# A change to a kernel

A Trainium2 kernel in raw Bass. Each change is traced through the code before it is run; then its result is given, and at the end why.

## The inputs

From the reference program:

~~~python
kernel_name = 'mk_cond_resid_d4_seqx_r4_4c448d'
~~~

The reference program's inputs, by name, type and shape:

~~~text
x: float32 [4, 512, 256]
itok_B_0_8: int32 [4]
itok_B_0_7: int32 [4]
itok_B_0_2: int32 [4]
L0_cond_W1: float32 [10, 256, 64]
L0_cond_b1: float32 [10, 64]
L0_cond_W2: float32 [10, 64, 256]
L0_cond_b2: float32 [10, 256]
L0_cond_gamma: float32 [10, 256]
L0_cond_beta: float32 [10, 256]
L1_cond_weight: float32 [8, 256, 256]
L1_cond_bias: float32 [8, 256]
L2_cond_expert_wi: float32 [4, 256, 1024]
L2_cond_expert_wo: float32 [4, 1024, 256]
L2_cond_share_wi: float32 [3, 256, 1024]
L2_cond_share_wo: float32 [3, 1024, 256]
L2_cond_gate_vecs: float32 [3, 4]
L2_cond_gate_w1: float32 [1024, 256]
L2_cond_gate_w2: float32 [256, 4]
L3_cond_W1: float32 [256, 64]
L3_cond_b1: float32 [64]
L3_cond_v: float32 [64]
~~~

## The kernel

This version passes the check below. Parts that the changes do not touch are left out, as marked.

~~~python
from contextlib import ExitStack
import concourse.bass as bass
from concourse import mybir
ALU = mybir.AluOpType
ACT = mybir.ActivationFunctionType
AX = mybir.AxisListType
F32 = mybir.dt.float32
F32R = mybir.dt.float32r
BF16 = mybir.dt.bfloat16
I32 = mybir.dt.int32
P = 128
NEG = -1e30
LN_EPS = 1e-5
GATE_TEMP = 0.1
class Steps:
    def __init__(self, sem, names, first=0):
        self.sem, self.names, self.first = sem, names.split(), first
    def at(self, i, name):
        return i * len(self.names) + (self.names.index(name) + 1 - self.first * len(self.names))
# ... lines 20 to 25 left out
):
    B, S, D = x.shape
    KD = D // P
    R = S // P
    A = L0_W1.shape[2]
    F = L2_share_wi.shape[2]
    CH = F // P
    NETS = 2 + L2_share_wi.shape[0]
    NG = NETS - 1
    SLOTS = NETS * CH
# ... lines 36 to 48 left out
    HB = 3
# ... lines 50 to 56 left out
    LATE_TSUM = SLOTS - CH
    HS = S // 2
    HALF0_END = SLOTS - CH // 2 - 1
    END_BASE, END_GATE = SLOTS // 2 + 2, HALF0_END + 2
    WARM_XT, WARM_SUBJ = 6, 3
    with ExitStack() as ctx:
        def sb(name, shape, dt=F32):
            return ctx.enter_context(nc.sbuf_tensor(name, shape, dt))
        def psum(name, shape):
            return ctx.enter_context(nc.psum_tensor(name, shape, F32))
        def sem(name):
            return ctx.enter_context(nc.semaphore(name))
# ... lines 69 to 71 left out
        ones = sb("ones", [P, P])
# ... lines 73 to 85 left out
        gate_prob = sb("gate_prob", [P, NT * NE])
        gv_max = sb("gv_max", [P, NT])
        gv_sum = sb("gv_sum", [P, NT])
        onehot = sb("onehot", [P, B, NT])
        pick = sb("pick", [P, B, NT])
        mix_done = sb("mix_done", [P, 1])
        NPAR = 6 + R
        par = sb("par", [P, B * NPAR])
        gate_w1 = sb("gate_w1", [P, NG * KD, D])
# ... lines 95 to 103 stand in the diff
        ONE_HI, ONE_LO = A, A + G
        w2b = sb("w2b", [ONE_HI + 1, D])
        w2, b2 = w2b[0:A], w2b
        w2_hi = sb("w2_hi", [2 * A, D], F32R)
        w2_lo = sb("w2_lo", [ONE_LO + 1, D], F32R)
        b1 = sb("b1", [A, 1])
        gamma = sb("gamma", [P, KD])
        beta = sb("beta", [P, KD])
        subj_w = sb("subj_w", [P, KD, D])
# ... lines 113 to 115 left out
        xbT = sb("xbT", [P, KD, S])
        hT = sb("hT", [A + 1, S])
        hT_hi = sb("hT_hi", [ONE_LO + 1, S], F32R)
        hT_both = sb("hT_both", [2 * A, S], F32R)
# ... lines 120 to 128 left out
        x1T = sb("x1T", [P, KD, S])
        next_x2T = sb("next_x2T", [P, KD, S])
        opT_hi = sb("opT_hi", [P, KD, S], F32R)
        opT_lo = sb("opT_lo", [P, KD, S], F32R)
        x2T_hi = sb("x2T_hi", [P, KD, S], F32R)
        x2T_lo = sb("x2T_lo", [P, KD, S], F32R)
        raw_wi = sb("raw_wi", [P, 2, KD, F // 2])
        raw_wo = sb("raw_wo", [P, 2, CH // 2, D])
# ... lines 137 to 140 left out
        hid_hi = sb("hid_hi", [P, HB, S], F32R)
        hid_lo = sb("hid_lo", [P, HB, S], F32R)
        netT = sb("netT", [P, NG, KD, S])
        x3T = sb("x3T", [P, KD, S])
# ... lines 145 to 148 left out
        gate_h = subj_w[:, :, 0:P]
# ... lines 150 to 153 left out
        gate_rec = sb("gate_rec", [P, 1])
        gates = sb("gates", [P, NG])
        attT = sb("attT", [A, S])
        att_split = sb("att_split", [2 * A, S], F32R)
        att_end = x1T[:, 0]
        v_columns = sb("v_columns", [P, 2])
        score_col = sb("score_col", [P, R])
# ... lines 161 to 164 left out
        VW = D + 2
        val_hi = sb("val_hi", [P, R, VW], F32R)
        val_lo = sb("val_lo", [P, R, VW], F32R)
        mask = sb("mask", [P, P], BF16)
# ... lines 169 to 184 left out
        tsum = sb("tsum", [P, VW], F32R)
# ... lines 186 to 207 left out
        ps_hid = psum("ps_hid", [P, HB, S])
        ps_net = psum("ps_net", [P, 3, S])
        ps_side = psum("ps_side", [P, 2, S])
        types_in, small_in, gate_in = sem("types_in"), sem("small_in"), sem("gate_in")
# ... lines 212 to 226 left out
        evac_act = Steps(sem("evac_act"), "g0 g1 g2 g3")
        evac_dve = Steps(sem("evac_dve"), "g0 g1 g2 g3")
        a_pe = Steps(sem("a_pe"), "hid adapt0 adapt1 y0 y1", 1)
        a_act = Steps(sem("a_act"), "xhi0 xhi1 hid_below hid_up subj_w_hi x1hi0 x1hi1", 1)
        a_dve = Steps(sem("a_dve"), "w1_hi xT0 xT1 xlo0 xlo1 w2_hi w2_up b2_hi b2_lo subj_wT hid_sum hid_hi hid_lo subj_w_lo sum0 sum1 stats sums mean var_eps "
                                    "norm turn0 turn1 xb0 xb1 x1T0 x1T1 x1lo0 x1lo1 x2T0 x2T1", 1)
        a_pool = Steps(sem("a_pool"), "w1_lo w2_lo rstd", 1)
        p_pe = Steps(sem("p_pe"), "xT0 xT1 hid0 adapt0 adapt1 hid1 adapt2 adapt3 subj_wT normT0 normT1 y0 y1")
        p_act = Steps(sem("p_act"), "xT0 xT1 hid0 xb0 hid1 xb1 norm0 subj_wT norm1")
        p_dve = Steps(sem("p_dve"), "stats0 sum1 stats1 aggr0 var_eps0 stats2 norm0 sum3 stats3 aggr1 var_eps1 x1T00 x1T01 norm1 x1T10 x1T11")
        p_pool = Steps(sem("p_pool"), "rstd0 shift0 rstd1 shift1")
        gate_sum = Steps(sem("gate_added"), "g0k0 g0k1 g1k0 g1k1 g2k0 g2k1 g3k0 g3k1")
        c_pe = Steps(sem("c_pe"), "gate_row att score_row tsum out0 out1 out2 out3")
        c_act = Steps(sem("c_act"), "gate_exp x3hi0 x3hi1 att_below att tile_exp wgt exp tsum_hi")
# ... lines 241 to 249 stand in the diff
        block = ctx.enter_context(nc.Block())
        def c_steps(i, final):
            return (e_pe, e_act, e_dve, 0) if final else (c_pe, c_act, c_dve, i)
        def score_banks(final):
            return (ps_side[:, 0, HS:S], ps_side[:, 1, 0:HS]) if final else (ps_side[:, 1],)
        def tsum_bank(final):
            return ps_net[0:3 * G, 0, 0:VW] if final else ps_side[:, 0, 0:D]
        def tile_cols(t):
            return slice(t * P, (t + 1) * P)
        def pair_to_split(q, last):
            if last and q >= SLOTS - CH - 1:
                return PAIRS - 2 + q - (SLOTS - CH - 1) if q <= SLOTS - CH else None
            return q // 2 + AHEAD - 1 if q % 2 == 0 else None
        def split_by_vector(b, p):
            return b == B - 1 and p >= PAIRS - 2
        def second_slots(q, last):
            if last and q >= SLOTS - CH // 2:
                return (q - 2, q - 1) if q == SLOTS - CH // 2 else (q - 1,)
            own = (q - LAG,) if q >= LAG else ()
            return own + (tuple(range(SLOTS - LAG, SLOTS)) if q == SLOTS - 1 else ())
        def ring(b, q):
            return (b * SLOTS + q) % HB
        def rows_half(h):
            return slice(h * HS, (h + 1) * HS)
        def chunks(q, last):
            if not (last and q >= SLOTS - CH):
                return [(q // 2, q % 2, slice(0, S), slice(0, S))]
            pair, rows = PAIRS - CH // 2 + q % (CH // 2), rows_half(int(q > HALF0_END))
            return [(pair, 0, rows, rows_half(0)), (pair, 1, rows, rows_half(1))]
# ... lines 279 to 284 left out
        def out_bank(t, mode):
            if mode == "late":
                return (ps_net[:, 1], ps_net[:, 2], ps_hid[:, 0], ps_hid[:, 1])[t][:, 0:VW]
            if mode == "final":
                return (ps_hid[:, 2], ps_side[:, 0], ps_side[:, 1], ps_net[:, 0])[t][:, 0:VW]
            return ps_side[:, t % 2, 0:VW]
        def adapted_bank(r):
            return (ps_net[:, 0], ps_net[:, 1], ps_hid[:, 0], ps_hid[:, 1])[r][:, 0:D]
        def side_by_side(weights):
            return weights[:, :, 0:A], weights[:, :, A:2 * A]
# ... lines 295 to 303 left out
        def _(sp):
            lang_row, subj_row, type_row = (a.rearrange("(o b) -> o b", o=1) for a in (lang_id, subj_id, type_id))
            def load_blocks(dst, src, sem):
                for k in range(KD):
                    for a in range(P // BK):
                        cols, part = slice(k * P + a * BK, k * P + (a + 1) * BK), slice(a * BK, (a + 1) * BK)
                        sp.dma_start(dst[part, k].rearrange("p (c e) -> p c e", e=BK),
                                     src[:, :, cols].rearrange("o (c j) e -> j (o c) e", j=BK)).then_inc(sem, 16)
            def place_rows(i):
                sp.wait_ge(c_dve.sem, c_dve.at(i, "row_blocks"))
                for a in range(P // BK):
                    for c in range(P // BK):
                        src = row_blocks[a * BK:(a + 1) * BK].rearrange("p (n s) -> p n s", s=P)[:, :, c * BK:(c + 1) * BK]
                        dst = x3_rows[c * BK:(c + 1) * BK].rearrange("p r (k d) -> p (r k) d", d=P)[:, :, a * BK:(a + 1) * BK]
                        sp.dma_start(dst, src).then_inc(rows_in, 16)
            def load_x(i):
                load_blocks(x_blocks, x[bass.ds(i, 1)], blocks_in)
                sp.dma_start(x_rows[:], x[bass.ds(i, 1)].rearrange("o (r p) d -> p (o r) d", p=P)).then_inc(x_in, 16)
            def load_params(i):
                lang = sp.value_load(lang_row[0:1, bass.ds(i, 1)], min_val=0, max_val=L0_W1.shape[0] - 1)
                la = bass.ds(lang, 1)
                with nc.allow_non_contiguous_dma(reason="a few vectors, one element to a partition"):
                    sp.dma_start(w1[:], L0_W1[la].rearrange("o (k p) a -> p (o k) a", p=P)).then_inc(w1_in, 16)
                    sp.dma_start(b1[:], L0_b1[la].rearrange("o a -> a o")).then_inc(b1_in, 16)
                    sp.dma_start(b2[ONE_HI:ONE_HI + 1], L0_b2[la]).then_inc(b2_in, 16)
                    sp.dma_start(w2[:], L0_W2[la].rearrange("o a d -> (o a) d")).then_inc(w2_in, 16)
                    sp.dma_start(beta[:], L0_beta[la].rearrange("o (k p) -> p (o k)", p=P)).then_inc(beta_in, 16)
                    sp.dma_start(gamma[:], L0_gamma[la].rearrange("o (k p) -> p (o k)", p=P)).then_inc(gamma_in, 16)
            def load_subject(i):
                subj = sp.value_load(subj_row[0:1, bass.ds(i, 1)], min_val=0, max_val=L1_weight.shape[0] - 1)
                su = bass.ds(subj, 1)
                if not (isinstance(i, int) and i == 0):
                    load_blocks(subj_blocks, L1_weight[su], subj_in)
                with nc.allow_non_contiguous_dma(reason="one element to a partition"):
                    sp.dma_start(subj_b[:], L1_bias[su].rearrange("o (k p) -> p (o k)", p=P)).then_inc(subj_b_in, 16)
            def load_resident():
# ... lines 340 to 346 stand in the diff
                sp.dma_start(gate_w2[:], L2_gate_w2.rearrange("(k p) g -> p k g", p=P)).then_inc(gate_in, 16)
            def load_gate():
                with nc.allow_non_contiguous_dma(reason="a small matrix, element by element into one row"):
                    for g in range(NG):
                        sp.dma_start(gate_w2_rows[0:1, g], L2_gate_w2[:, g:g + 1].rearrange("(o d) g -> o (d g)", o=1)).then_inc(gate_row_in, 16)
                sp.dma_start(gate_w1[:], L2_gate_w1.rearrange("(c p) d -> p c d", p=P)).then_inc(gate_in, 16)
            def load_half(b, h, kind):
                slot, net, part = h % 2, NET_AT[h // 2], h % 2
                if not (isinstance(b, int) and b == 0 and h < 2):
                    sp.wait_ge(w_lo_ready, b * PAIRS + HP * (h - 1))
# ... lines 357 to 362 left out
                sp.dma_start(raw_wi[:, slot], wi.rearrange("o (k p) f -> p (o k) f", p=P)).then_inc(raw_in[slot], 16)
                sp.dma_start(raw_wo[:, slot], wo.rearrange("o (c p) d -> p (o c) d", p=P)).then_inc(raw_in[slot], 16)
            def store(i, half):
                sp.wait_ge(c_dve.sem, c_dve.at(i, f"out{2 * half + 1}"))
                store_rows(sp, i, slice(2 * half, 2 * half + 2), out_rows)
            def batch(b, first, last):
                kind = None
                for h in range(HALVES):
                    if h == 2:
                        kind = sp.value_load(type_row[0:1, bass.ds(b, 1)], min_val=0, max_val=NT - 1)
                    if first and h == 1:
                        load_resident()
                        sp.wait_ge(raw_in[0], 32)
# ... lines 376 to 379 left out
                    if h == 3 and not last:
                        sp.wait_ge(x2_lo_ready, KD * (b + 1))
                        load_x(b + 1)
                    if first and 2 <= h < 2 + GATE_COPIES:
                        done = h - 2
                        if done:
                            sp.wait_ge(gate_rows_in, 16 * done)
                        else:
                            sp.wait_ge(gate_row_in, 16 * NG)
                        sp.dma_start(gate_w2_rows[1 << done:2 << done], gate_w2_rows[0:1 << done]).then_inc(gate_rows_in, 16)
# ... lines 390 to 404 left out
            sp.wait_ge(e_dve.sem, e_dve.at(0, "late1"))
            store_rows(sp, LATE, slice(0, 2), norm)
            sp.wait_ge(e_dve.sem, e_dve.at(0, "out1"))
            store_rows(sp, B - 1, slice(0, 2), out_rows)
            for t in (2, 3):
                sp.wait_ge(e_dve.sem, e_dve.at(0, f"out{t}"))
                store_rows(sp, B - 1, slice(t, t + 1), out_rows)
            sp.wait_ge(out_stored, 32 * B + 16)
        @block.tensor
        def _(pe):
            mm = nc.tensor.matmul
# ... lines 416 to 454 left out
            def stage_a(slot, i, after_c):
                if slot == A_SLOT["hid"]:
                    if after_c:
                        pe.wait_ge(c_dve.sem, c_dve.at(i - 2, "out3"))
# ... lines 459 to 461 left out
                    product_both(ps_side[:, 0], w1_st, (a_dve.sem, a_dve.at(i, "xlo1"))).then_inc(a_pe.sem, 1)
                if slot == A_SLOT["adapt"]:
                    for t in range(2):
# ... lines 465 to 468 left out
                        adapt_half(ps_side[:, t], t).then_inc(a_pe.sem, 1)
# ... lines 470 to 475 left out
            def prologue():
# ... lines 477 to 480 left out
                for h in range(2):
                    pe.wait_ge(x0_in[h], 16)
                    transpose_half(ps_side[:, h], x_rows, h).then_inc(p_pe.sem, 1)
# ... lines 484 to 488 left out
                transpose_subj(ps_net[:, 2]).then_inc(p_pe.sem, 1)
# ... lines 490 to 506 left out
            def adapted_rows(r):
# ... lines 508 to 516 left out
                mm(adapted_bank(r), hT[:, tile_cols(r)], w2b[:], start=(r % 2 == 1), stop=True).then_inc(p_pe.sem, 1)
            def normalised_rows(h):
# ... lines 519 to 521 left out
                transpose_half(ps_side[:, h], norm, h).then_inc(p_pe.sem, 1)
# ... lines 523 to 554 left out
            def transpose_rows(t, bank):
                for r in (2 * t, 2 * t + 1):
                    for k in range(KD):
                        c = (r % 2) * D + k * P
                        last = nc.tensor.transpose(bank[:, c:c + P], x3T[:, k, r * P:(r + 1) * P], ident[:])
                return last
            def stage_c(slot, i):
# ... lines 562 to 566 left out
                if slot == C_SLOT["att"]:
                    pe.wait_ge(att_w_ready, 2)
                    pe.wait_ge(c_act.sem, c_act.at(i, "x3hi1"))
                    product_both(ps_side[:, 0], att_w_st, (c_dve.sem, c_dve.at(i, "x3lo1"))).then_inc(c_pe.sem, 1)
                attention(slot, i, False)
            def score_row(slot, i):
                if slot == C_SLOT["scores"]:
                    row = score_banks(False)[0]
                    pe.wait_ge(c_dve.sem, c_dve.at(i, "att_lo"))
                    mm(row, ones_r[:], att_split[:], start=True, stop=True).then_inc(c_pe.sem, 1)
            def attention(slot, i, final):
                if slot == (LATE_TSUM if i == LATE else C_SLOT["tsum"]):
# ... lines 579 to 587 left out
            def pooled(tiles, i, mode):
                pe.wait_ge(c_dve.sem, c_dve.at(i, "tsum_lo"))
                for t in tiles:
                    if tiles[0] == 2 and mode == "loop":
                        pe.wait_ge(c_dve.sem, c_dve.at(i, f"out{t - 2}"))
                    mm(out_bank(t, mode), prob_hi[:, tile_cols(t)], val_hi[:, t], start=True, stop=False)
                    mm(out_bank(t, mode), prob_hi[:, tile_cols(t)], val_lo[:, t], start=False, stop=False)
                for t in tiles:
                    mm(out_bank(t, mode), prob_lo[:, tile_cols(t)], val_hi[:, t], start=False, stop=False)
                pe.wait_ge(c_dve.sem, c_dve.at(i, "wgt_lo"))
                for t in tiles:
                    mm(out_bank(t, mode), wgt_st[:, tile_cols(t)], tsum[:], start=False, stop=True).then_inc(c_pe.sem, 1)
            def last_gates(slot):
                if slot == END_GATE:
                    pe.wait_ge(c_dve.sem, c_dve.at(LATE, "tsum_lo"))
                    pe.wait_ge(gate_sum.sem, gate_sum.at(B - 1, "g3k1"))
                    gate_columns().then_inc(e_pe.sem, 1)
# ... lines 605 to 626 stand in the diff
                pooled((2, 3), LATE, "late")
                pe.wait_ge(e_dve.sem, e_dve.at(0, "ones"))
                pe.wait_ge(e_act.sem, e_act.at(0, "edge"))
                for t in range(R):
                    last = mm(tsum_bank(True), edge_diag[:, 3 * G * t:3 * G * (t + 1)], last_values[:, t], start=(t == 0), stop=(t == R - 1))
                last.then_inc(e_pe.sem, 1)
                for half in range(2):
                    last_pooled(half)
            def last_pooled(half):
                tiles = (2 * half, 2 * half + 1)
                pe.wait_ge(e_act.sem, e_act.at(0, f"exp{half}"))
                if half:
                    pe.wait_ge(e_dve.sem, e_dve.at(0, "max11"))
                for t in tiles:
                    mm(out_bank(t, "final"), prob[:, 1, tile_cols(t)], last_values[:, t], start=True, stop=False)
                pe.wait_ge(e_dve.sem, e_dve.at(0, "tsum_lo"))
                pe.wait_ge(e_pool.sem, e_pool.at(0, f"wgt_lo{half}"))
                for t in tiles:
                    mm(out_bank(t, "final"), wgt_st[0:3 * G, tile_cols(t)], tsum[0:3 * G], start=False, stop=True).then_inc(e_pe.sem, 1)
            def first_product(b, q, first, halved):
# ... lines 647 to 652 left out
                if not (first and q < HB):
                    pe.wait_ge(hid_lo_ready, b * SLOTS + q - HB + 1)
                for t, (pair, n, rows, cols) in enumerate(tiles):
                    w, c = pair % RING, slice(n * P, (n + 1) * P)
                    dst = ps_hid[:, ring(b, q), cols]
                    for k in range(KD):
                        if q == 0:
                            pe.wait_ge(x2_hi_ready, KD * b + k + 1)
                        mm(dst, wi_lo[:, w, k, c], x2T_hi[:, k, rows], start=(k == 0), stop=False)
                        mm(dst, wi_hi[:, w, k, c], x2T_hi[:, k, rows], start=False, stop=False)
                    for k in range(KD):
                        if q == 0:
                            pe.wait_ge(x2_lo_ready, KD * b + k + 1)
                        last = mm(dst, wi_hi[:, w, k, c], x2T_lo[:, k, rows], start=False, stop=(k == KD - 1))
# ... lines 667 to 675 left out
            def second_product_halved(b, q):
# ... lines 677 to 683 left out
                pe.wait_ge(hid_hi_ready, b * SLOTS + q + 1)
# ... lines 685 to 690 left out
                pe.wait_ge(hid_lo_ready, b * SLOTS + q + 1)
# ... lines 692 to 695 left out
            def second_product(b, q, first, halved):
# ... lines 697 to 700 left out
                pe.wait_ge(hid_hi_ready, b * SLOTS + q + 1)
# ... lines 702 to 708 left out
                pe.wait_ge(hid_lo_ready, b * SLOTS + q + 1)
# ... lines 710 to 737 left out
        def _(act):
            fn = nc.scalar.activation
            def stage_a(slot, i, after_c):
                if 0 <= slot - A_SLOT["xT"] < KD:
                    k = slot - A_SLOT["xT"]
                    act.wait_ge(a_dve.sem, a_dve.at(i, f"xT{k}"))
                    if after_c:
                        act.wait_ge(c_pe.sem, c_pe.at(i - 2, "att"))
                    fn(opT_hi[:, k], xT[:, k], ACT.Copy).then_inc(a_act.sem, 1)
                if slot == A_SLOT["hid"]:
                    act.wait_ge(a_pe.sem, a_pe.at(i, "hid"))
                    fn(hT[0:A], ps_side[A:P, 0], ACT.Copy).then_inc(a_act.sem, 1)
                if slot == A_SLOT["hid"] + 1:
                    act.wait_ge(a_dve.sem, a_dve.at(i, "hid_hi"))
                    fn(hT_both[0:A], f32(hT_hi[0:A]), ACT.Copy).then_inc(a_act.sem, 1)
                if slot == A_SLOT["subj_w"]:
                    act.wait_ge(a_dve.sem, a_dve.at(i, "subj_wT"))
                    fn(subj_wT_hi[:], subj_wT, ACT.Copy).then_inc(a_act.sem, 1)
                if slot == A_SLOT["x1_hi"]:
                    for k in range(KD):
                        act.wait_ge(a_dve.sem, a_dve.at(i, f"x1T{k}"))
                        fn(opT_hi[:, k], x1T[:, k], ACT.Copy).then_inc(a_act.sem, 1)
            def stage_c(slot, i):
                if slot == C_SLOT["logits"]:
                    act.wait_ge(c_dve.sem, c_dve.at(i, "gate_max"))
                    fn(gate_e[:], gate_logits[:], ACT.Exp, bias=neg_gmax[:], accum_out=gate_den[:]).then_inc(c_act.sem, 1)
                if slot == C_SLOT["x3_split"]:
                    for k in range(KD):
                        act.wait_ge(c_dve.sem, c_dve.at(i, f"comb{k}3"))
                        fn(opT_hi[:, k], x3T[:, k], ACT.Copy).then_inc(c_act.sem, 1)
                if slot == C_SLOT["att"]:
                    act.wait_ge(c_pe.sem, c_pe.at(i, "att"))
                    fn(attT[:], ps_side[A:P, 0], ACT.Copy).then_inc(c_act.sem, 1)
                if slot == C_SLOT["att"] + 1:
                    act.wait_ge(c_dve.sem, c_dve.at(i, "att_sum"))
                    fn(attT[:], attT[:], ACT.Tanh).then_inc(c_act.sem, 1)
                attention(slot, i, False)
            def attention(slot, i, final):
# ... lines 776 to 784 left out
                if slot == (LATE_TSUM if i == LATE else C_SLOT["tsum"]):
                    tile_sums_copy(c_pe, c_act, i, tsum[:, 0:D], False)
            def tile_exponentials(i):
                act.wait_ge(c_dve.sem, c_dve.at(i, "neg_top"))
                for t in range(R):
                    last = fn(tile_exp[:, tile_cols(t)], score_banks(False)[0][:, tile_cols(t)], ACT.Exp, bias=neg_top[:, t:t + 1],
# ... lines 791 to 795 left out
            def weight_exp(t, f):
                return fn(wgt[:, f, tile_cols(t)], max_row[:, tile_cols(t)], ACT.Exp, bias=w_bias[:, t:t + 1], scale=-1.0)
            def prob_exp(t, f):
                return fn(prob[:, f, tile_cols(t)], prob[:, f, tile_cols(t)], ACT.Exp, bias=score_col[:, t:t + 1])
            def tile_sums_copy(pe_s, act_s, n, dst, final):
                act.wait_ge(pe_s.sem, pe_s.at(n, "tsum"))
                fn(dst, tsum_bank(final), ACT.Copy).then_inc(act_s.sem, 1)
            def gate_hidden():
                act.wait_ge(e_pe.sem, e_pe.at(0, "gate_h"))
                for o in range(KD):
                    last = fn(gate_h[:, o], ps_side[:, 0, o:o + 1].to_broadcast([P, P]), ACT.Relu)
                last.then_inc(e_act.sem, 1)
            def gated(n):
                half = netT[:, n, :, rows_half(1)]
                act.wait_ge(e_dve.sem, e_dve.at(0, "gates"))
                fn(half, half, ACT.Copy, scale=gates[:, GATE_OF[n]:GATE_OF[n] + 1]).then_inc(e_act.sem, 1)
            def last_gates(slot):
                if slot == END_GATE - 1:
                    act.wait_ge(end_row_ready, 1)
                    fn(netT[:, NG - 1, :, 0:HS], ps_net[:, GROUP_BANKS[NG - 1][0]].rearrange("p (k s) -> p k s", k=KD), ACT.Copy).then_inc(e_act.sem, 1)
                    gate_hidden()
                if slot == END_GATE:
                    act.wait_ge(e_dve.sem, e_dve.at(0, "gate_max"))
                    fn(gate_e[:], ps_side[:, 1, 0:NG], ACT.Exp, bias=neg_gmax[:], accum_out=gate_den[:]).then_inc(e_act.sem, 1)
                if slot == END_GATE + 1:
                    gated(1)
# ... lines 822 to 835 stand in the diff
                    fn(norm[:, t], out_bank(t, "late")[:, 0:D], ACT.Copy, scale=rden_late[:, t:t + 1]).then_inc(e_act.sem, 1)
            def last_probabilities():
                def weights(h):
                    act.wait_ge(e_dve.sem, e_dve.at(0, "max21" if h else "bias"))
                    for t in (2 * h, 2 * h + 1):
                        last = weight_exp(t, 1)
                    last.then_inc(e_act.sem, 1)
                def probabilities(h):
                    act.wait_ge(e_dve.sem, e_dve.at(0, f"arg{h}"))
                    for t in (2 * h, 2 * h + 1):
                        last = prob_exp(t, 1)
                    last.then_inc(e_act.sem, 1)
                edge_exp(e_dve, e_act, 0, edge_diag[:].rearrange("p (t w) -> p t w", w=3 * G + 1)[:, :, 0:3 * G:G],
                         below_top[:].rearrange("p (t o) -> p t o", o=1).to_broadcast([P, R, 3]))
                weights(0)
                probabilities(0)
                tile_sums_copy(e_pe, e_act, 0, tsum[0:3 * G], True)
                weights(1)
                probabilities(1)
            def split_weights(b, p, free):
                w, half = p % RING, p // HP
                act.wait_ge(raw_in[half % 2], 32 * ((HALVES // 2) * b + half // 2 + 1))
                if free:
                    act.wait_ge(net_chunk_done, b * SLOTS + 2 * (p - RING) + 2)
                c = slice((p % HP) * 2 * P, (p % HP + 1) * 2 * P)
                fn(wi_hi[:, w], raw_wi[:, half % 2, :, c], ACT.Copy)
                raw, net = raw_wo[:, half % 2, 2 * (p % HP):2 * (p % HP) + 2], NET_AT[half // 2]
                if net < 2:
                    act.wait_ge(mix_ready, 1)
                    fn(wo_hi[:, w], raw, ACT.Copy, scale=expert_weight(b, net))
                    fn(raw, raw, ACT.Copy, scale=expert_weight(b, net)).then_inc(w_hi_ready, 1)
                else:
                    fn(wo_hi[:, w], raw, ACT.Copy).then_inc(w_hi_ready, 1)
            def split_x2(b):
                for k in range(KD):
                    act.wait_ge(a_dve.sem, a_dve.at(b, f"x2T{k}"))
                    fn(x2T_hi[:, k], next_x2T[:, k], ACT.Copy).then_inc(x2_hi_ready, 1)
            def evacuate(b, net):
                act.wait_ge(net_chunk_done, b * SLOTS + GROUP_END[net])
                if net == 0 and b > 0:
                    act.wait_ge(c_dve.sem, c_dve.at(b - 1, "comb13"))
                fn(netT[:, net, 1], ps_net[:, GROUP_BANKS[net][1]], ACT.Copy).then_inc(evac_act.sem, 1)
            def batch(b, first, last):
                for q in range(SLOTS):
                    if not (first and q < HB):
                        act.wait_ge(net_chunk_done, b * SLOTS + q - HB + 1)
                    if last and q == END_GATE + 1:
                        gated(0)
                    act.wait_ge(hid_done, b * SLOTS + q + 1)
                    fn(hid_hi[:, ring(b, q)], ps_hid[:, ring(b, q)], ACT.Relu).then_inc(hid_hi_ready, 1)
# ... lines 886 to 910 left out
            for h in range(2):
                rows = slice(h * R // 2, (h + 1) * R // 2)
                act.dma_start(x_rows[:, rows], x[0:1, rows_half(h)].rearrange("o (r p) d -> p (o r) d", p=P)).then_inc(x0_in[h], 16)
# ... lines 914 to 916 left out
            for h in range(2):
                act.wait_ge(p_pe.sem, p_pe.at(0, f"xT{h}"))
                fn(x1T[:, :, rows_half(h)], halves(ps_side[:, h]), ACT.Copy).then_inc(p_act.sem, 1)
            def adapter_hidden(h):
                act.wait_ge(p_pe.sem, p_pe.at(0, f"hid{h}"))
                fn(hT[0:A, rows_half(h)], ps_hid[0:A, h, 0:HS], ACT.Relu, bias=b1[:]).then_inc(p_act.sem, 1)
# ... lines 923 to 926 left out
            def normalise(h):
                act.wait_ge(p_pool.sem, p_pool.at(0, f"shift{h}"))
                r = 2 * h
                fn(norm[:, r], adapted_bank(r), ACT.Identity, bias=neg_shift[:, r:r + 1], scale=rstd[:, r:r + 1]).then_inc(p_act.sem, 1)
# ... lines 931 to 934 left out
            def first_wo(p):
                fn(wo_hi[:, p], raw_wo[:, 0, 2 * p:2 * (p + 1)], ACT.Copy).then_inc(w_hi_ready, 1)
# ... lines 937 to 948 left out
            fn(first_subj_wT.rearrange("p k d -> p (k d)"), ps_net[:, 2], ACT.Copy).then_inc(p_act.sem, 1)
# ... lines 950 to 968 left out
            act.wait_ge(e_pool.sem, e_pool.at(0, "late3"))
            store_rows(act, LATE, slice(2, 4), norm)
        @block.vector
        def _(dve):
            v = nc.vector
            def stage_a(slot, i):
# ... lines 975 to 987 left out
                if slot == A_SLOT["w2"]:
                    dve.wait_ge(w2_in, 16 * (i + 1))
                    v.tensor_copy(w2_hi[0:A], w2[:]).then_inc(a_dve.sem, 1)
                    v.tensor_copy(w2_hi[A:P], w2[:]).then_inc(a_dve.sem, 1)
# ... lines 992 to 998 left out
                if slot == A_SLOT["hid"]:
# ... lines 1000 to 1004 left out
                    v.tensor_scalar(hT_hi[0:A], hT[0:A], 0.0, None, ALU.max).then_inc(a_dve.sem, 1)
# ... lines 1006 to 1048 left out
                if 0 <= slot - A_SLOT["y"] < KD:
# ... lines 1050 to 1053 left out
                    v.scalar_tensor_tensor(out=next_x2T[:, k], in0=ps_side[:, k], scalar=subj_b[:, k:k + 1], in1=x1T[:, k],
# ... lines 1055 to 1061 left out
            def make_mask(i, final):
                _, _, dve_s, n = c_steps(i, final)
                v.scalar_tensor_tensor(out=shut[:], in0=tile_sign[:], scalar=par_of(i)[:, 2:3], in1=own_tile[:], op0=ALU.is_equal, op1=ALU.max)
                v.tensor_scalar(mask[:], rel_sign[:], par_of(i)[:, 2:3], NEG, ALU.is_equal, ALU.mult).then_inc(dve_s.sem, 1)
            def gate_chain(part, i, final):
                pe_s, act_s, dve_s, n = c_steps(i, final)
                if part == 1:
                    if final:
                        dve.wait_ge(e_pe.sem, e_pe.at(0, "logits"))
                    else:
                        dve.wait_ge(c_dve.sem, c_dve.at(i, "gate_scores"))
                    v.tensor_reduce(neg_gmax[:], ps_side[:, 1, 0:NG] if final else gate_logits[:], AX.X, ALU.max, negate=True).then_inc(dve_s.sem, 1)
                if part == 2:
                    dve.wait_ge(act_s.sem, act_s.at(n, "gate_exp"))
                    v.reciprocal(gate_rec[:], gate_den[:]).then_inc(dve_s.sem, 1)
                    dve.wait_ge(dve_s.sem, dve_s.at(n, "gate_rec"))
                    v.tensor_scalar(gates[:], gate_e[:], gate_rec[:, 0:1], None, ALU.mult).then_inc(dve_s.sem, 1)
                    dve.wait_ge(dve_s.sem, dve_s.at(n, "gates"))
                    dve.wait_ge(base_ready, i + 1)
            def last_gates(slot):
# ... lines 1082 to 1088 stand in the diff
                    for part in (1, 2):
                        gate_chain(part, B - 1, True)
                for n in {END_GATE: (0,), END_GATE + 1: (1, 2), END_GATE + 2: (3,)}.get(slot, ()):
                    if n > 0:
                        dve.wait_ge(e_dve.sem, e_dve.at(0, f"comb{n - 1}"))
                    half = x3T[:, :, rows_half(0)]
                    v.scalar_tensor_tensor(out=half, in0=netT[:, n, :, rows_half(0)], scalar=gates[:, GATE_OF[n]:GATE_OF[n] + 1], in1=half,
                                           op0=ALU.mult, op1=ALU.add).then_inc(e_dve.sem, 1)
            def last_gate_terms():
                dve.wait_ge(net_chunk_done, (B - 1) * SLOTS + HALF0_END + 1)
                v.tensor_copy(end_row[:], ps_net[:, GROUP_BANKS[NG - 1][0]].rearrange("p (k s) -> p k s", k=KD)[:, :, 0]).then_inc(end_row_ready, 1)
# ... lines 1100 to 1104 left out
            def last_rows():
                half = x3T[:, :, rows_half(1)]
                dve.wait_ge(e_pool.sem, e_pool.at(0, "comb1"))
                v.scalar_tensor_tensor(out=half, in0=netT[:, NG - 2, :, rows_half(1)],
                                       scalar=gates[:, GATE_OF[NG - 2]:GATE_OF[NG - 2] + 1], in1=half, op0=ALU.mult, op1=ALU.add).then_inc(e_dve.sem, 1)
                dve.wait_ge(e_dve.sem, e_dve.at(0, "mid"))
                dve.wait_ge(net_chunk_done, B * SLOTS)
                for k in range(KD):
                    v.scalar_tensor_tensor(out=half[:, k], in0=ps_net[:, GROUP_BANKS[NG - 1][1], k * HS:(k + 1) * HS],
                                           scalar=gates[:, GATE_OF[NG - 1]:GATE_OF[NG - 1] + 1], in1=half[:, k],
                                           op0=ALU.mult, op1=ALU.add).then_inc(e_dve.sem, 1)
                v.memset(last_values[:, :, D:VW], 1.0).then_inc(e_dve.sem, 1)
            def stage_c(slot, i):
                def here(name):
                    dve.wait_ge(c_dve.sem, c_dve.at(i, name))
                if slot == C_SLOT["mask"]:
# ... lines 1121 to 1126 left out
                if slot == C_SLOT["gate_scores"]:
# ... lines 1128 to 1130 left out
                    for g in range(NG):
                        last = v.scalar_tensor_tensor(out=prob[:].rearrange("p f (g d) -> p (f g) d", d=D)[:, g], in0=ps_side[:, 0, 0:D], scalar=0.0, in1=gate_w2_rows[:, g],
# ... lines 1133 to 1135 left out
                if slot == C_SLOT["gates"]:
                    gate_chain(2, i, False)
                if 0 <= slot - C_SLOT["comb"] < NG:
                    n = slot - C_SLOT["comb"]
                    for k in range(KD):
                        if n > 0:
                            here(f"comb{k}{n - 1}")
                        v.scalar_tensor_tensor(out=x3T[:, k], in0=netT[:, n, k], scalar=gates[:, GATE_OF[n]:GATE_OF[n] + 1], in1=x3T[:, k],
                                               op0=ALU.mult, op1=ALU.add).then_inc(c_dve.sem, 1)
                if slot == C_SLOT["x3_split"]:
                    for k in range(KD):
                        dve.wait_ge(c_act.sem, c_act.at(i, f"x3hi{k}"))
                        v.tensor_tensor(opT_lo[:, k], x3T[:, k], f32(opT_hi[:, k]), ALU.subtract).then_inc(c_dve.sem, 1)
                if slot == C_SLOT["row_blocks"]:
                    here("comb13")
                    for k in range(KD):
                        blocks = row_blocks.rearrange("p (r k s) -> p r k s", k=KD, s=P)[:, :, k]
                        last = v.transpose(blocks, x3T[:, k].rearrange("p (r s) -> p r s", s=P))
# ... lines 1154 to 1160 stand in the diff
                    dve.wait_ge(rows_in, 16 * (P // BK) ** 2 * (i + 1))
                    v.tensor_copy(val_hi[:, :, 0:D], x3_rows[:]).then_inc(c_dve.sem, 1)
                    here("val_hi")
                    v.tensor_tensor(val_lo[:, :, 0:D], x3_rows[:], f32(val_hi[:, :, 0:D]), ALU.subtract).then_inc(c_dve.sem, 1)
            def prefix_scan(row, part, gate, initial):
                c = slice(part.start + 1, part.stop + 1)
                return v.tensor_tensor_scan(prefix_max[:, c], row, gate.to_broadcast([P, part.stop - part.start]), initial, ALU.max, ALU.min)
            def suffix_scan(row, part, gate, initial):
                c = slice(part.stop - 1, part.start - 1 if part.start else None, -1)
                return v.tensor_tensor_scan(suffix_max[:, c], row[:, ::-1], gate.to_broadcast([P, part.stop - part.start]), initial, ALU.max, ALU.min)
# ... lines 1171 to 1176 left out
            def exponents(part, f):
                n = (part.stop - part.start) // P
                return v.tensor_tensor(prob[:, f, part].rearrange("p (t j) -> p t j", j=P),
                                       mask[:].rearrange("p (o j) -> p o j", o=1).to_broadcast([P, n, P]),
# ... lines 1181 to 1196 left out
            def tops():
                pre, suf = prefix_max[:, P:S + 1:P], suffix_max[:, 0:S:P]
# ... lines 1199 to 1210 left out
            def vector_tile_sums(i):
# ... lines 1212 to 1226 left out
                v.tensor_copy(tsum[:, D:VW], tile_den[:]).then_inc(c_dve.sem, 1)
                here("den_hi")
                v.tensor_tensor(tsum[G:2 * G, D:VW], tile_den[G:2 * G], f32(tsum[G:2 * G, D:VW]), ALU.subtract).then_inc(c_dve.sem, 1)
            def split_tile_sums(i):
                dve.wait_ge(c_act.sem, c_act.at(i, "tsum_hi"))
                v.tensor_tensor(tsum[G:2 * G, 0:D], tsum_bank(False)[G:2 * G], f32(tsum[G:2 * G, 0:D]), ALU.subtract).then_inc(c_dve.sem, 1)
            def attention(slot, i, final):
# ... lines 1234 to 1236 left out
                if slot == C_SLOT["att"] + 1:
                    dve.wait_ge(c_act.sem, c_act.at(i, "att"))
                    v.tensor_scalar(att_split[0:A], attT[:], att_v[0:A], None, ALU.mult).then_inc(c_dve.sem, 1)
# ... lines 1240 to 1242 left out
                if slot == C_SLOT["scores"]:
                    dve.wait_ge(c_pe.sem, c_pe.at(i, "score_row"))
                    diag = prob[:, 0].rearrange("p (t j) -> p t j", j=P)
                    v.tensor_tensor(diag, row.rearrange("p (t j) -> p t j", j=P),
                                    ident[:].rearrange("p (o j) -> p o j", o=1).to_broadcast([P, R, P]), ALU.mult).then_inc(c_dve.sem, 1)
                    here("diag")
                    v.tensor_reduce(score_col[:], diag, AX.X, ALU.add).then_inc(c_dve.sem, 1)
# ... lines 1250 to 1278 left out
            def last_attention():
                rows, par_c = score_banks(True), par_of(B - 1)
                def here(name):
                    dve.wait_ge(e_dve.sem, e_dve.at(0, name))
                def done(ins):
                    ins.then_inc(e_dve.sem, 1)
                for h in range(2):
                    dve.wait_ge(e_pe.sem, e_pe.at(0, f"score_row{h}"))
# ... lines 1287 to 1294 left out
                dve.wait_ge(e_act.sem, e_act.at(0, "score_col"))
# ... lines 1296 to 1317 left out
                dve.wait_ge(e_act.sem, e_act.at(0, "tsum"))
# ... lines 1319 to 1327 left out
                for half in range(2):
                    tiles = (2 * half, 2 * half + 1)
                    for t in tiles:
                        dve.wait_ge(e_pe.sem, e_pe.at(0, f"out{t}"))
# ... lines 1332 to 1363 left out
            def parameters(slot):
                par_v = par[:].rearrange("p (b n) -> p b n", n=NPAR)
                if slot == 0:
                    dve.wait_ge(small_in, 80)
# ... lines 1368 to 1486 left out
            def evacuate(b, net):
                dve.wait_ge(net_chunk_done, b * SLOTS + GROUP_END[net])
                v.tensor_copy(netT[:, net, 0], ps_net[:, GROUP_BANKS[net][0]]).then_inc(evac_dve.sem, 1)
# ... lines 1490 to 1506 left out
            def batch(b, first, last):
                for q in range(SLOTS):
                    dve.wait_ge(hid_hi_ready, b * SLOTS + q + 1)
# ... lines 1510 to 1533 left out
            v.memset(ones[:], 1.0).then_inc(zeros_ready, 1)
            v.memset(hT[A:A + 1], 1.0).then_inc(zeros_ready, 1)
# ... lines 1536 to 1540 left out
            v.memset(f32(hT_hi[A:ONE_LO + 1]), 0.0).then_inc(const_step, 1)
# ... lines 1542 to 1556 left out
        def _(pool):
            g = nc.gpsimd
            def stage_a(slot, i):
# ... lines 1560 to 1562 left out
                if slot == A_SLOT["w2"]:
                    pool.wait_ge(a_dve.sem, a_dve.at(i, "w2_hi"))
                    g.tensor_tensor(w2_lo[0:A], w2[:], f32(w2_hi[0:A]), ALU.subtract).then_inc(a_pool.sem, 1)
# ... lines 1566 to 1568 left out
            def last_rows():
                pool.wait_ge(base_ready, B)
                half = x3T[:, :, rows_half(1)]
                for n in range(NG - 2):
                    if n > 0:
                        pool.wait_ge(e_pool.sem, e_pool.at(0, f"comb{n - 1}"))
                    pool.wait_ge(e_act.sem, e_act.at(0, f"gated{n}"))
                    g.tensor_tensor(half, netT[:, n, :, rows_half(1)], half, ALU.add).then_inc(e_pool.sem, 1)
                part = slice(2 * G, 3 * G)
                pool.wait_ge(c_pe.sem, c_pe.at(LATE, "out3"))
                for h in range(2):
                    rows = rows_half(h)
                    pool.wait_ge(e_act.sem, e_act.at(0, f"wgt{h}"))
# ... lines 1582 to 1587 left out
                for t in (2, 3):
                    pool.wait_ge(e_act.sem, e_act.at(0, f"late{t}"))
# ... lines 1590 to 1600 left out
            def batch(b, first, last):
                for q in range(SLOTS):
# ... lines 1603 to 1609 left out
                    if q == (END_BASE if last else A_SLOT["base"]):
# ... lines 1611 to 1613 left out
                        g.tensor_tensor(x3T[:], f32(x2T_hi[:]), f32(x2T_lo[:]), ALU.add).then_inc(base_ready, 1)
# ... lines 1615 to 1624 left out
                g.tensor_tensor(rstd[:, rows], var_eps[:, rows], half_pow[:, rows], ALU.pow).then_inc(p_pool.sem, 1)
                pool.wait_ge(p_pool.sem, p_pool.at(0, f"rstd{h}"))
                g.tensor_tensor(neg_shift[:, r], neg_mean[:, r], rstd[:, r], ALU.mult).then_inc(p_pool.sem, 1)
            pool.wait_ge(first_wi_hi, 1)
            g.tensor_tensor(wi_lo[:, 0], raw_wi[:, 0, :, 0:2 * P], f32(wi_hi[:, 0]), ALU.subtract).then_inc(first_wi_lo, 1)
            pool.wait_ge(w_hi_ready, 1)
            g.tensor_tensor(wo_lo[:, 0], raw_wo[:, 0, 0:2], f32(wo_hi[:, 0]), ALU.subtract).then_inc(w_lo_ready, 1)
            for p in range(1, AHEAD):
                split_weights(0, p)
# ... lines 1634 to 1640 stand in the diff
            g.iota(tile_i[:], pattern=[[1, R]], base=0, channel_multiplier=-1)
            g.iota(prob[:, 0, 0:P].bitcast(I32), pattern=[[1, P]], base=0, channel_multiplier=-1).then_inc(const_ready, 1)
            g.tensor_tensor(tile_row[:], ident[:, 0:R], ident[:, G:G + R], ALU.add).then_inc(const_ready, 1)
            pool.wait_ge(const_ready, 5)
            g.tensor_tensor(tile_row[:], tile_row[:], ident[:, 2 * G:2 * G + R], ALU.add)
            g.tensor_scalar(jcol[:, 0], jcol_i[:], 1.0, None, ALU.add)
            g.tensor_scalar(jcol[:, 1], jcol_i[:], -1.0, float(S), ALU.mult, ALU.add).then_inc(rel_ready, 1)
            batch(0, True, False)
            for b in range(1, B - 1):
# ... lines 1650 to 1674 left out
~~~

## The check

Each version is built for the chip and then run in the instruction-level simulator with its race detector on. The run must end, and the outputs must be finite and agree with the reference within bounds. A version can fail by a data race, a semaphore race, a deadlock, NaN or inf, wrong values, a read of memory that it has not written, or a refusal by the build. The simulator fills memory that was never written with NaN and refuses most reads of bytes that still belong to an earlier tile. The race detector takes semaphore waits and drains, with what follows from them, as order. Queue order serves between TensorE's matmuls and transposes, except in the row-tile case below; on another engine it does not order a compute instruction's write after an earlier compute instruction's read, whatever the distance. It also counts as data races, when nothing orders them, two engines on one PSUM bank and 32-partition quadrant, reads included; two matmuls from different row tiles of one tiling mode into one bank and quadrant; and two Pool instructions in which different Q7 cores both read or both write the same 16 partitions, the cores being counted from each operand's start partition. A wait on an engine's compute instruction covers its earlier compute instructions. Most reads of SBUF or PSUM bytes last written under another tensor's name are refused, padding included.

## Change 1, to the kernel above

~~~diff
--- before.py
+++ after.py
@@ -95,9 +95,9 @@
         gate_w2 = sb("gate_w2", [P, KD, NG])
         att_w = sb("att_w", [P, KD, A])
         att_w_st = sb("att_w_st", [P, KD, 2 * A], F32R)
-        att_b = sb("att_b", [A, 1])
+        att_b = sb("att_b", [P, 1])
         att_v = sb("att_v", [P, 1])
-        att_v_bc = sb("att_v_bc", [P, P])
+        att_v_bc = sb("att_v_bc", [P, 2, P])
         x_rows = sb("x_rows", [P, R, D])
         w1 = sb("w1", [P, KD, A])
         w1_st = sb("w1_st", [P, KD, 2 * A], F32R)
@@ -241,9 +241,9 @@
         c_dve = Steps(sem("c_dve"), "gate_hi gate_lo gate_scores gate_max gate_rec gates comb00 comb10 comb01 comb11 comb02 comb12 comb03 comb13 x3lo0 x3lo1 row_blocks mask "
                                     "att_sum att_hi att_lo diag score_col prefix max1 suffix tops top neg_top sel own bias max2 val_hi val_lo arg sums sum_columns den_hi den_lo "
                                     "wgt_hi phi plo wgt_lo tsum_lo den0 rden0 out0 out1 den1 rden1 out2 out3")
-        e_pe = Steps(sem("e_pe"), "gate_h logits att0 att1 score_row0 score_row1 rows0 rows1 score_col tsum out0 out1 out2 out3")
-        e_act = Steps(sem("e_act"), "last0 gate_h gate_exp gated0 gated1 att0 att1 att_up rows0 rows1 score_col edge wgt0 exp0 tsum wgt1 exp1 late2 late3")
-        e_dve = Steps(sem("e_dve"), "mask v_columns gate_max gate_rec gates comb0 comb1 comb2 comb3 mid last10 last11 ones prefix0 prefix1 suffix "
+        e_pe = Steps(sem("e_pe"), "gate_h logits att0 rows0 att1 score_row0 rows1 score_row1 score_col tsum out0 out1 out2 out3")
+        e_act = Steps(sem("e_act"), "last0 gate_h gate_exp gated0 gated1 att0 rows0 att1 rows1 score_col edge wgt0 exp0 tsum wgt1 exp1 late2 late3")
+        e_dve = Steps(sem("e_dve"), "mask v_columns v_wide gate_max gate_rec gates comb0 comb1 comb2 comb3 mid last10 last11 ones prefix0 prefix1 suffix "
                                     "tops top below sel max10 own max20 bias arg0 max11 max21 arg1 late_den0 late_den1 late_rden tsum_lo "
                                     "late0 late1 den0 den1 rden0 out0 out1 den2 den3 rden1 out2 out3")
         e_pool = Steps(sem("e_pool"), "comb0 comb1 wgt_hi0 wgt_lo0 wgt_hi1 wgt_lo1 late2 late3")
@@ -340,7 +340,7 @@
                 sp.dma_start(type_bc_i[:], type_id.rearrange("(o b) -> o b", o=1).to_broadcast([P, B])).then_inc(types_in, 16)
                 sp.dma_start(gate_vecs[:], L2_gate_vecs.rearrange("(o t) e -> o (t e)", o=1).to_broadcast([P, NT * NE])).then_inc(small_in, 16)
                 with nc.allow_non_contiguous_dma(reason="two vectors, one element to a partition"):
-                    sp.dma_start(att_b[:], L3_b1.rearrange("(a o) -> a o", o=1)).then_inc(small_in, 16)
+                    sp.dma_start(att_b[0:A], L3_b1.rearrange("(a o) -> a o", o=1)).then_inc(small_in, 16)
                     for part in (slice(0, A), slice(A, P)):
                         sp.dma_start(att_v[part], L3_v.rearrange("(a o) -> a o", o=1)).then_inc(small_in, 16)
                 sp.dma_start(att_w[:], L3_W1.rearrange("(k p) a -> p k a", p=P)).then_inc(small_in, 16)
@@ -605,22 +605,28 @@
                 if slot == END_GATE + 1:
                     pe.wait_ge(e_act.sem, e_act.at(0, "gate_h"))
                     gate_scores().then_inc(e_pe.sem, 1)
+            def last_att(h):
+                for k in range(KD):
+                    pe.wait_ge(e_dve.sem, e_dve.at(0, f"last1{k}" if h else "comb3"))
+                    for n in range(2):
+                        last = mm(ps_hid[n * A:(n + 1) * A, 2, tile_cols(h)], att_w[:, k], x3T[:, k, tile_cols(2 * h + n)],
+                                  start=(k == 0), stop=(k == KD - 1), skip_group_check=True)
+                last.then_inc(e_pe.sem, 1)
+            def last_scores(h):
+                pe.wait_ge(e_dve.sem, e_dve.at(0, "v_wide"))
+                pe.wait_ge(e_act.sem, e_act.at(0, f"att{h}"))
+                for n in range(2):
+                    last = mm(score_banks(True)[h][:, tile_cols(n)], att_v_bc[:, n], att_end[:, tile_cols(h)], start=True, stop=True)
+                last.then_inc(e_pe.sem, 1)
             def last_attention():
-                rows = score_banks(True)
+                last_att(0)
+                transpose_rows(0, ps_hid[:, 0]).then_inc(e_pe.sem, 1)
+                last_att(1)
+                last_scores(0)
+                transpose_rows(1, ps_hid[:, 1]).then_inc(e_pe.sem, 1)
+                last_scores(1)
                 for h in range(2):
-                    for k in range(KD):
-                        pe.wait_ge(e_dve.sem, e_dve.at(0, f"last1{k}" if h else "comb3"))
-                        last = mm(ps_hid[0:A, h, 0:HS], att_w[:, k], x3T[:, k, rows_half(h)], start=(k == 0), stop=(k == KD - 1))
-                    last.then_inc(e_pe.sem, 1)
-                for h in range(2):
-                    pe.wait_ge(e_act.sem, e_act.at(0, f"att{h}"))
-                    mm(rows[h], att_v_bc[0:A], att_end[0:A, rows_half(h)], start=True, stop=True).then_inc(e_pe.sem, 1)
-                for h in range(2):
-                    transpose_rows(h, ps_hid[:, h]).then_inc(e_pe.sem, 1)
-                pe.wait_ge(e_dve.sem, e_dve.at(0, "v_columns"))
-                pe.wait_ge(e_act.sem, e_act.at(0, "att_up"))
-                for t in range(R // 2):
-                    last = mm(ps_hid[:, 2, t:R:R // 2], att_end[:, tile_cols(t)], v_columns[:], start=True, stop=True)
+                    last = mm(ps_hid[:, 2, S // 2 + 2 * h:S // 2 + 2 * h + 2], att_end[:, tile_cols(h)], v_columns[:], start=True, stop=True)
                 last.then_inc(e_pe.sem, 1)
                 pooled((0, 1), LATE, "late")
                 pe.wait_ge(e_act.sem, e_act.at(0, "rows1"))
@@ -822,14 +828,11 @@
             def last_rows():
                 for h in range(2):
                     act.wait_ge(e_pe.sem, e_pe.at(0, f"att{h}"))
-                    fn(att_end[0:A, rows_half(h)], ps_hid[0:A, h, 0:HS], ACT.Tanh, bias=att_b[:]).then_inc(e_act.sem, 1)
-                act.wait_ge(e_act.sem, e_act.at(0, "att1"))
-                fn(att_end[A:P, rows_half(0)], att_end[0:A, rows_half(1)], ACT.Copy).then_inc(e_act.sem, 1)
-                for h in range(2):
+                    fn(att_end[:, tile_cols(h)], ps_hid[:, 2, tile_cols(h)], ACT.Tanh, bias=att_b[:]).then_inc(e_act.sem, 1)
                     act.wait_ge(e_pe.sem, e_pe.at(0, f"rows{h}"))
                     fn(last_values[:, 2 * h:2 * h + 2, 0:D], ps_hid[:, h].rearrange("p (r d) -> p r d", d=D), ACT.Copy).then_inc(e_act.sem, 1)
                 act.wait_ge(e_pe.sem, e_pe.at(0, "score_col"))
-                fn(score_col[:], ps_hid[:, 2, 0:R], ACT.Copy).then_inc(e_act.sem, 1)
+                fn(score_col[:], ps_hid[:, 2, S // 2:S // 2 + R], ACT.Copy).then_inc(e_act.sem, 1)
             def late_out():
                 act.wait_ge(e_dve.sem, e_dve.at(0, "late_rden"))
                 for t in (2, 3):
@@ -1082,7 +1085,13 @@
                 if slot == SLOTS - CH + 1:
                     make_mask(B - 1, True)
                     v.tensor_copy(v_columns[0:A, 0:1], att_v[0:A])
+                    v.tensor_copy(att_b[A:P], att_b[0:A])
                     v.tensor_copy(v_columns[A:P, 1:2], att_v[A:P]).then_inc(e_dve.sem, 1)
+                if slot == SLOTS - CH + 2:
+                    dve.wait_ge(e_dve.sem, e_dve.at(0, "v_columns"))
+                    for n in range(2):
+                        last = v.tensor_copy(att_v_bc[:, n], v_columns[:, n:n + 1].to_broadcast([P, P]))
+                    last.then_inc(e_dve.sem, 1)
                 if slot == END_GATE - 1:
                     last_gate_terms()
                 if slot == END_GATE:
@@ -1154,7 +1163,7 @@
                     last.then_inc(c_dve.sem, 1)
                 if slot == C_SLOT["att"]:
                     dve.wait_ge(c_act.sem, c_act.at(i, "att_below"))
-                    v.scalar_tensor_tensor(out=attT[:], in0=ps_side[0:A, 0], scalar=att_b[:], in1=attT[:],
+                    v.scalar_tensor_tensor(out=attT[:], in0=ps_side[0:A, 0], scalar=att_b[0:A], in1=attT[:],
                                            op0=ALU.add, op1=ALU.add).then_inc(c_dve.sem, 1)
                 attention(slot, i, False)
                 if slot == C_SLOT["val"]:
@@ -1634,7 +1643,6 @@
             pool.wait_ge(small_in, 80)
             pool.wait_ge(zeros_ready, 2)
             g.tensor_copy(ones_r[:], ones[:])
-            g.tensor_copy(att_v_bc[:], att_v[:].to_broadcast([P, P]))
             g.tensor_copy(side_by_side(att_w_st)[0], att_w[:]).then_inc(att_w_ready, 1)
             pool.wait_ge(att_w_ready, 1)
             g.tensor_tensor(side_by_side(att_w_st)[1], att_w[:], f32(side_by_side(att_w_st)[0]), ALU.subtract).then_inc(att_w_ready, 1)
~~~

### Trace

1. The diff, hunk by hunk.
   - Buffers: `att_b` grows from [A, 1] to [P, 1]; `att_v_bc` grows from [P, P] to [P, 2, P], 512 bytes more per partition.
   - Step names: `e_pe` and `e_act` are reordered, `att_up` goes, and `e_dve` gains `v_wide`.
   - SP: the `att_b` load now targets `att_b[0:A]`.
   - PE: `last_att(h)` now writes `ps_hid[..., 2, tile_cols(h)]` in two partition halves. `last_scores(h)` uses K = 128. The transposes interleave, and score columns go to bank 2 from column S//2.
   - ACT: tanh reads `ps_hid[:, 2, tile_cols(h)]`; the copy to the upper half goes; `score_col` reads from S//2.
   - DVE: copies of `att_b` and `att_v_bc` at two slots near the end; `att_b[0:A]` as scalar in `stage_c`.
   - Pool: the `att_v_bc` copy goes.

2. Shapes. `attT` is [A, S] and `att_split` is [2 * A, S], while `A:P` is used as a half, so A = 64. `comb{k}` has k in 0 and 1, so KD = 2 and D = 256. `out0` to `out3` give R = 4, S = 512 and HS = 256. One index of `ps_hid` is 512 fp32, which is 2 KiB, exactly one bank.

3. Semaphore order. PE emits att0 (`last_att(0)`), rows0, att1, score_row0, rows1, score_row1, score_col. The `e_pe` string lists `att0 rows0 att1 score_row0 rows1 score_row1 score_col`, which matches. ACT emits att0, rows0, att1, rows1, score_col, and the `e_act` string agrees. On DVE, `v_columns` is emitted at slot SLOTS - CH + 1 and `v_wide` one slot later, before `gate_max` at END_GATE = SLOTS - CH//2 + 1 whenever CH exceeds 2. The counts fit.

4. Could the new interleaving deadlock? ACT's first tanh needs att0, which needs `comb3` from DVE only. rows0 needs nothing new. att1 needs `last10` and `last11`, which DVE produces from `e_pool` comb1, `mid` and `net_chunk_done`. Pool's comb1 needs ACT's `gated0` and `gated1`, placed before att0 in `e_act`. `last_scores(0)` needs ACT att0, already fed. No printed line closes a cycle.

5. Operands of the new att matmul. `att_w[:, k]` is [128, 64] and `x3T[:, k, tile_cols(2 * h + n)]` is [128, 128], so each output is [64, 128], at partitions 0 or 64: two column tiles of one row position. Do the `start` flags destroy each other's sums? The order is k0n0, k0n1, k1n0, k1n1. The Trainium skill's PSUM page states that a first matmul clears bits for the bank in the quadrants written. n = 0 touches quadrants 0 and 1, and n = 1 touches 2 and 3, so the groups are independent. For h = 1 the start clears the bits of h = 0's columns but not their data, and that group has ended. The sums survive.

6. New data for the scores. `att_v_bc[:, n]` is a broadcast of `v_columns[:, n]`, whose written halves are 0:64 in column 0 and 64:128 in column 1; the initialisation of the other halves is in left-out lines, and the score-column matmul used the same K = 128 operand before. The `v_wide` wait in `last_scores` covers the copies. `att_b[A:P]` is written before `v_columns` on DVE. Its reader, ACT's tanh, waits `e_pe` att0, PE waited `comb3`, and `comb3` is a later DVE step, so a wait on DVE covers the copy. Both reads are fed.

7. Bank 2 traffic between PE and ACT. PE runs
   `last_att(0)`, `transpose_rows(0, ps_hid[:, 0])`, `last_att(1)`.
   ACT runs, for h = 0,
   `act.wait_ge(e_pe.sem, e_pe.at(0, "att0"))`, then
   `fn(att_end[:, tile_cols(0)], ps_hid[:, 2, tile_cols(0)], ACT.Tanh, ...)`.
   That tanh reads bank 2, columns 0 to 127, all four quadrants. `last_att(1)` writes bank 2, columns 128 to 255, all four quadrants. The bytes differ, but the bank and quadrants are the same.

   What holds `last_att(1)` until the tanh is finished? Its only waits are `pe.wait_ge(e_dve.sem, e_dve.at(0, f"last1{k}"))`. The PE wait on `e_act` att0 stands in `last_scores(0)`, which comes after `last_att(1)`.

8. Does `last10` imply ACT's att0 indirectly? DVE's `last_rows` waits `e_pool` comb1, then `mid`, then `net_chunk_done` at B * SLOTS, and emits `last10` and `last11`. Pool's comb1 waits `base_ready`, comb0 and `gated{n}`. In `e_act`, `gated1` is position 5 and `att0` position 6, so that wait ends one increment short of the tanh. `net_chunk_done` is PE's own. None of these follows from ACT's att0. The DVE call sites are left out, yet the printed body of `last_rows` contains no wait on att0.

   The reverse order is also open: ACT waits only for `e_pe` att0, which fires before `last_att(1)` is issued. The two accesses are therefore unordered in both directions.

9. The old code wrote `ps_hid[0:A, h, 0:HS]`, a bank per half, so att1 in bank 1 ran beside ACT reading bank 0. Moving both halves into bank 2 removed that separation. The PSUM page says a TensorE write and a ScalarE read on one bank and quadrant collide even at disjoint columns, and the check counts that as a data race.

10. Remaining places. The score-column matmuls write bank 2 after `last_scores(1)`, whose wait on `att1` also covers the att0 tanh. `transpose_rows(1, ps_hid[:, 1])` runs beside ACT's copy of bank 0, a different bank. `score_row0` and `score_row1` go to `ps_side` banks 0 and 1, as before. ACT's `score_col` read waits the last of these matmuls. These close.

11. Weighing. Sums, step counts and operand legality hold up. The fault is step 7: PE's `last_att(1)` into bank 2 is unordered with ACT's tanh of att0 from bank 2. It does not depend on hidden values, since no wait chain from the tanh reaches PE before those matmuls. The expected first failure is a PSUM bank conflict reported as a data race.

Verdict before the run: it fails with a data race (chance of passing: 5 in 100).

### Result

The version failed with a data race.

~~~text
PsumBankConflict: PSUM bank conflict (core 0): PE WRITE(ps_hid) and the earlier Activation READ(ps_hid) both use PSUM bank 2, partitions 0-31, and nothing orders them: the earlier instruction is Activation instruction #477 and engine PE is only synchronized with Activation instructions through #476.
Prior Instruction I-4862 : ACT Activation wait:S[e_pe]>=3 out=[dt.float32@x1T_set:[[1024, 128], [1, 128]]] in=[dt.float32@ps_hid_set+1024:[[1536, 128], [1, 128]], dt.float32@att_b_set:[[1, 128], [1, 1]], 1, 0] func=ActivationFunctionType.Tanh  update:S[e_act]++1
Current Instruction I-3706 :  PE Matmult wait:S[e_dve]>=12 out=[dt.float32@ps_hid_set+1152:[[1536, 64], [1, 128]]] in=[dt.float32@x3T_set+256:[[1024, 128], [1, 128]], dt.float32@att_w_set:[[128, 128], [1, 64]]] start_tensor_calc=True stop_tensor_calc=False tile_size=(128, 64) tile_position=(0, 0) 
~~~

## Trying a fix

Steps 7 and 8 found it. Activation #477 is the `att0` tanh reading `ps_hid_set+1024`. PE's I-3706, `last_att(1)` at +1152, waits only `e_dve` 12, `last10`, which carries Activation only through #476. A wait on `e_act` `att0` before `last_att(1)` must supply the order.

~~~diff
--- before.py
+++ after.py
@@ -622,4 +622,5 @@
                 last_att(0)
                 transpose_rows(0, ps_hid[:, 0]).then_inc(e_pe.sem, 1)
+                pe.wait_ge(e_act.sem, e_act.at(0, "att0"))
                 last_att(1)
                 last_scores(0)
~~~

The tanh increments `e_act` on completion, so all four writes of `last_att(1)` follow its read of bank 2. It needs only `e_pe` `att0`, issued earlier, so no cycle arises, and no step count or space changes. The score-column matmuls already follow `att1` through `last_scores(1)`. The remaining risk is a second fault hidden until now, likely in left-out readers of the score rows or the initialisation of `v_columns`. Chance of passing: 87 in 100.

The patched version passed the check.

The pass confirms that the added wait cures the conflict in the simulator; the patched version was not run on a chip. It gives up the overlap of the `last_att(1)` matmuls with the first tanh and keeps every line of the change. The message says that PE is "only synchronized with Activation instructions through #476"; it does not say which wait carried that order. The printed lines show no other place to mend.

## Why change 1 failed

The rule that decides the case is bank and quadrant, not address, in both the message and the Trainium skill's PSUM page. Before the change, the halves had banks 0 and 1 (`ps_hid[0:A, h, 0:HS]`), so the second matmuls could run beside the first tanh without a wait.

A chip is exposed too: that page measured error 1004 and wrong reads for overlapping TensorE writes and ScalarE reads, even at disjoint columns.

The trace in hindsight. The forecast was right. Steps 7 and 8 decided it: the write into the tanh's bank, and the printed wait chain ending one `e_act` increment short, 5 against 6. Step 9 named the lost protection correctly.

Step 6 left the unwritten halves of `v_columns` to left-out lines, and step 8 noted that DVE's call sites are left out. The failing run reached `last_att(1)`, so step 4's question of a deadlock before that point is settled: there is none. The patched version keeps the step names, the `v_columns` operand, the `att_b` copy and both halves in bank 2, so steps 3, 5 and 6 hold in the simulator.

To carry over. When a change packs two pipelined halves into the same quadrants of one PSUM bank, check that the second half's matmul is ordered, directly or through other waits, with the other engine's read of the first half, even if their columns are disjoint.
